# A change to a kernel

A Trainium2 kernel in raw Bass. Each change is traced through the code before it is run; then its result is given, and at the end why.

## The inputs

The reference program's inputs, by name, type and shape:

~~~text
x: float32 [32, 128, 128]
ctx_1024: float32 [32, 77, 128]
g_xattn: float32 [1]
g_ffn: float32 [1]
L0_xattn_w_q: float32 [128, 128]
L0_xattn_w_k: float32 [128, 128]
L0_xattn_w_v: float32 [128, 128]
L0_xattn_w_o: float32 [128, 128]
L0_ffn_sW1: float32 [1, 128, 512]
L0_ffn_sb1: float32 [1, 512]
L0_ffn_sW2: float32 [1, 512, 128]
L0_ffn_sb2: float32 [1, 128]
L0_ffn_rW1: float32 [15, 128, 256]
L0_ffn_rb1: float32 [15, 256]
L0_ffn_rW2: float32 [15, 256, 128]
L0_ffn_rb2: float32 [15, 128]
L0_ffn_gW: float32 [128, 15]
L0_ffn_gb: float32 [15]
~~~

## The kernel

This version passes the check below. Parts that the changes do not touch are left out, as marked.

~~~python
import math
from contextlib import ExitStack
import concourse.bass as bass
from concourse import mybir
P = 128
F32 = mybir.dt.float32
F32R = mybir.dt.float32r
I32 = mybir.dt.int32
U32 = mybir.dt.uint32
ALU = mybir.AluOpType
ACT = mybir.ActivationFunctionType
AX = mybir.AxisListType
EPS = 1e-5
def flamingo_kernel(nc, x, ctxT, g_xattn, g_ffn, wqT, wkT, wvT, woT, w1_chunks, b1_cols, sW2, packs, sb2,
                    gW, gb, ident, masks, picks, consts, out):
    B, S, D = x.shape
    KP = ctxT.shape[1] // B
    KV = KP - 1
    H, DK = 16, 8
    HQ = 4
    HG = H // HQ
    GR = HQ * DK
    KS = 3 * GR
    KT = KS + HQ
    QIN, KIN = 4 * 16, 3 * 16
    GB = 4
    NG = B // GB
    GT = GB * S
    GK = GB * KP
    EP = gW.shape[1]
    E = EP - 1
    NCH = w1_chunks.shape[1]
    CR, CS = 2, 4
    K = 3
    SCALE = float(DK) ** -0.5
    HALF = NG // 2
    BT = HALF * GT
    BLK = 256
    BC = BLK // P
    NB = BT * K // BLK + E - 1
    NU = 2 * NB
    NW = -(-NB // 3)
    NX = NY = 4
    AREA = 4096
    SPARE = (E - 1) * AREA + BT + 2 * BLK
    HALF_ROWS = (E + 1) * AREA
    WPK = packs.shape[2]
    VP = 64
    ROUTE = 13
    PIECES = -(-NCH // 4)
    TABLE_AT = HALF * GB + 9
    xd = nc.dram_tensor("rows_by_expert", [2 * HALF_ROWS, D], F32)
    qd = nc.dram_tensor("q_split", [2, P, 2, GT], F32)
    kd = nc.dram_tensor("k_split", [2, P, 2, HQ * GK], F32)
    yd = [nc.dram_tensor(f"outs_by_block{h}", [NB * BLK, D], F32) for h in range(2)]
    with ExitStack() as ctx:
        def sb(name, shape, dt=F32):
            return ctx.enter_context(nc.sbuf_tensor(name, shape, dt))
        def sem(name):
            return ctx.enter_context(nc.semaphore(name))
# ... lines 61 to 72 left out
        after = con[:, 0:P]
# ... lines 74 to 77 left out
        before = con[:, at + 3 * E:at + 4 * E]
# ... lines 79 to 157 left out
        GBACK = GB * K * D
# ... lines 159 to 163 left out
        psum = ctx.enter_context(nc.psum_tensor("psum", [P, 8, 512], F32))
# ... lines 165 to 180 left out
        w_raw_next = [sem(f"w_raw{r}_next") for r in range(2)]
        rows_in = [sem(f"rows{r}_in") for r in range(NX)]
        pack_in = [sem(f"pack{r}_in") for r in range(NX)]
        rows_out = [sem(f"rows{r}_out") for r in range(NY)]
        back_in = [sem(f"back{j}_in") for j in range(NG - 1)]
        last_in = [sem(f"last{k}_in") for k in range(K)]
# ... lines 187 to 239 left out
        x2_hi_ready = sem("x2_hi_ready")
        x2_lo_ready = sem("x2_lo_ready")
        lg_done = sem("lg_done")
        soft_exp = sem("soft_exp")
        route_step = sem("route_step")
        rank_done = sem("rank_done")
# ... lines 246 to 280 left out
        MOE_IN = 6 * 16
        def front_bank(g, j):
            return psum[:, (5, 6, 7, 4)[j] if g == 0 else j if g == 1 else 5, :]
        def rank_ps(r):
            return psum[:, 6 if r < NG - 2 else 5, 256:256 + GB * EP]
        def logit_ps(r):
            return psum[:, 6 if r < NG - 2 else 5, 320:320 + GB * EP]
        table_ps = psum[:, 5, 384:512]
        def loads_of(g):
            return g // 2 + g % 2
        @block.sync
        def _(sp):
            def load_x(g):
                sp.dma_start(x_all[:, g * GB:(g + 1) * GB, :], x[g * GB:(g + 1) * GB, :, :].rearrange("b t d -> t b d")).then_inc(x_in[g], 16)
            def load_ctx(g):
                if g >= 2:
                    sp.wait_ge(v_done, g - 1)
                sp.dma_start(ctx_buf[:, g % 2, :], ctxT[:, g * GK:(g + 1) * GK]).then_inc(ctx_in[g % 2], 16)
# ... lines 299 to 306 left out
            def first_k(b):
                sp.wait_ge(k_sent, 16)
                for r, m in enumerate((0, 0, 1)):
                    sp.dma_start(k_heads[r * GR:(r + 1) * GR, 0, :, b].bitcast(F32).rearrange("p g h k -> p g (h k)"),
                                 kd[0].rearrange("(g p) m c -> m p g c", g=HG)[m, :, :, b * HQ * KP:(b + 1) * HQ * KP]).then_inc(k0_in[b], 16)
# ... lines 312 to 326 left out
            def zero_q(g, done):
                ends = P if g < 2 else KT
                sp.dma_start(q_stack[KS:ends, g % 2].bitcast(F32).rearrange("p g (b s) -> p (g b) s", b=GB), zero_rows[KS:ends, :].bitcast(F32).unsqueeze(1).broadcast_to([ends - KS, HG * GB, S])
                             ).then_inc(done, 16)
            def first_q(b):
                sp.wait_ge(q_sent, 16)
                for r, m in enumerate((0, 1, 0)):
                    sp.dma_start(q_stack[r * GR:(r + 1) * GR, 0, :, b * S:(b + 1) * S].bitcast(F32), qd[0].rearrange("(g p) m t -> m p g t", g=HG)[m, :, :, b * S:(b + 1) * S]
                                 ).then_inc(q0_in[b], 16)
# ... lines 336 to 343 left out
            def load_w1(p):
                ends = min(p * 4 + 4, NCH)
                sp.dma_start(w_raw[:, p % 2, 0:ends - p * 4, :], w1_chunks[:, p * 4:ends, :]).then_inc(w_raw_in[p % 2], 16)
            def pad_rows(h, e):
                row = sp.value_load(pad_row[0:1, h * E + e:h * E + e + 1], min_val=0, max_val=2 * HALF_ROWS - BLK)
                sp.dma_start(xd[bass.ds(row, BLK), :].rearrange("(p c) d -> p (c d)", c=BC), zeros[:, 0:BC * D]).then_inc(pads_in[h], 16)
# ... lines 350 to 412 left out
            for t in range(B):
# ... lines 414 to 427 left out
                if t == 27 or t == 29:
                    sp.wait_ge(pads_ready, 1)
                    for e in range(E // 2) if t == 27 else range(E // 2, E):
                        pad_rows(0, e)
            for u in range(NX):
                load_rows(u)
                load_pack(u)
            def store_rows(u):
                half, v = divmod(u, NB)
                sp.wait_ge(y_ready, u + 1)
                sp.dma_start(yd[half][v * BLK:(v + 1) * BLK, :].rearrange("(p c) d -> p c d", c=BC), y_rows[u % NY]).then_inc(rows_out[u % NY], 16)
# ... lines 439 to 453 left out
        def _(pool):
# ... lines 455 to 464 left out
            def pow1(g):
                pool.wait_ge(ln1_step, 3 * g + 3)
                if g >= 1:
                    pool.wait_ge(xn_ready, g * GB)
                nc.gpsimd.tensor_tensor(rstd1[:], var1[:], half_pow[:], ALU.pow).then_inc(ln1_rstd, 1)
            def pow2(r):
                pool.wait_ge(ln2_step, 2 * r + 2)
                if r >= 1:
                    pool.wait_ge(xn2_ready, r * GB)
                nc.gpsimd.tensor_tensor(rstd2[:], var2[:], half_pow[:], ALU.pow).then_inc(ln2_rstd, 1)
# ... lines 475 to 544 left out
            def pow_logits(r):
                pool.wait_ge(route_step, r * ROUTE + 4)
                nc.gpsimd.tensor_tensor(expd[:], euler[:].unsqueeze(2).broadcast_to([P, GB, E + K]), shifted[:], ALU.pow).then_inc(soft_exp, 1)
            later = [(NG - 3, m) for m in range(1, GB * K)] + [(r, m) for r in (NG - 2, NG - 1) for m in range(GB * K)]
# ... lines 549 to 567 left out
        def _(act):
            def lead_k(g):
                act.wait_ge(k_done, g + 1)
                if g >= 1:
                    act.wait_ge(k_masks_done, g)
                nc.scalar.activation(k_parts[:, 0, :], front_bank(g, 0)[:, 0:GK], ACT.Copy).then_inc(k_hi_ready, 1)
            def xT_leaves(g):
                act.wait_ge(xT_done, g + 1)
                nc.scalar.activation(xnT[:], front_bank(g, 1), ACT.Copy).then_inc(xT_out, 1)
            def lead_q(g):
                act.wait_ge(q_done, g + 1)
                if g >= 1:
                    act.wait_ge(q_sent, g * 16)
                nc.scalar.activation(q_parts[:, 0, :], front_bank(g, 2), ACT.Copy).then_inc(q_hi_ready, 1)
# ... lines 582 to 588 left out
            def apply2(r, first, end):
                act.wait_ge(shift2_ready, r + 1)
                for b in range(first, end):
                    ins = nc.scalar.activation(xn2_all[:, r * GB + b, :], x_all[:, r * GB + b, :], ACT.Identity, bias=shift2[:, b:b + 1], scale=rstd2[:, b:b + 1])
                ins.then_inc(xn2_ready, end - first)
            def lead_x2(r):
                act.wait_ge(x2T_done, r + 1)
                nc.scalar.activation(x2_hi[:], psum[:, 5, :], ACT.Copy).then_inc(x2_hi_ready, 1)
            def exp_logits(r):
                act.wait_ge(route_step, r * ROUTE + 4)
                nc.scalar.activation(expd[:], shifted[:], ACT.Exp).then_inc(soft_exp, 1)
            def max_rows(n):
                act.wait_ge(mT_done, n + 1)
                b, u = n % GB, n // GB % 2
                nc.scalar.activation(q_stack[KS:KT, u, :, b * S:(b + 1) * S], m_ps.rearrange("h (g s) -> h g s", g=HG), ACT.Copy).then_inc(m_ready, 1)
# ... lines 604 to 610 left out
            def oT_leaves(n):
                act.wait_ge(av_done, n + 1)
                if n >= 2:
                    act.wait_ge(t1_done, n - 1)
                nc.scalar.activation(oT[:, n % 2, :], a_ps[:, 0:2 * S], ACT.Copy).then_inc(oT_ready, 1)
            def onT_leaves(n):
                act.wait_ge(t2_done, n + 1)
                if n >= 2:
                    act.wait_ge(wo_done, n - 1)
                nc.scalar.activation(onT[:, n % 2, :], onT_ps, ACT.Copy).then_inc(onT_ready, 1)
            def lead_w1(p):
                chunks = slice(p * 4, min(p * 4 + 4, NCH))
                act.wait_ge(w_raw_in[p % 2] if p < 2 else w_raw_next[p % 2], max(p // 2, 1) * 16)
                nc.scalar.activation(w1[:, 0, chunks, :], w_raw[:, p % 2, 0:chunks.stop - p * 4, :], ACT.Copy).then_inc(w1_lead, 1)
            act.wait_ge(w_in, 6 * 16)
            nc.scalar.activation(ident_r[:], ident_sb[:], ACT.Copy).then_inc(id_ready, 1)
            lead_k(0)
            apply1(0, 0, GB)
            xT_leaves(0)
            lead_q(0)
            lead_k(1)
            act.wait_ge(picks_in, 16)
            nc.scalar.activation(k_heads[KS:P, 1].rearrange("p g b h k -> p g (b h k)"), picks_raw.unsqueeze(1).broadcast_to([P - KS, HG, HQ * GK]),
                                 ACT.Copy).then_inc(picks_ready[1], 1)
            apply1(1, 0, GB)
            xT_leaves(1)
            lead_q(1)
            act.wait_ge(gate_in, 32)
            nc.scalar.activation(tanh_g[:], gates[:], ACT.Tanh).then_inc(tanh_done, 1)
            for t in range(B):
                g, o = divmod(t, GB)
                ahead = g + 2 < NG
                max_rows(t)
                if t >= 2:
                    onT_leaves(t - 2)
                if o == 1 and ahead:
                    xT_leaves(g + 2)
                exps(t, 0)
                exps(t, 1)
                if t >= 1:
                    oT_leaves(t - 1)
                if o == 0 and ahead:
                    apply1(g + 2, 0, 2)
                if o == 3 and 1 <= g < NG:
                    apply2(g - 1, 2, GB)
                exps(t, 2)
                exps(t, 3)
                if o == 0 and ahead:
                    apply1(g + 2, 2, GB)
                if o == 1 and ahead:
                    lead_q(g + 2)
                if o == 1 and g >= 2:
                    exp_logits(g - 2)
                if o == 2 and ahead:
                    lead_k(g + 2)
                if o == 2 and 1 <= g < NG:
                    apply2(g - 1, 0, 2)
                if o == 3 and g >= 1:
                    lead_x2(g - 1)
                if t % 3 == 2 and t // 3 < PIECES:
                    lead_w1(t // 3)
            def lead_rows(u):
                act.wait_ge(turned, u + 1)
                if u >= 2:
                    act.wait_ge(l1_done, (u - 1) * CR)
                nc.scalar.activation(xs_hi[u % 2], psum[:, u % 2, 0:BLK], ACT.Copy).then_inc(xs_hi_ready, 1)
            def gelu(u):
                if u >= 2:
                    act.wait_ge(l2_done, u - 1)
                act.wait_ge(pack_in[u % NX], (u // NX + 1) * 16)
                for c in range(CR):
                    act.wait_ge(l1_done, u * CR + c + 1)
                    nc.scalar.activation(hid[u % 2][:, c, :], psum[:, 2 + c, 0:BLK], ACT.Gelu,
                                         bias=pack_now[u % NX][:, WPK - CR + c:WPK - CR + c + 1]).then_inc(gelu_done, 1)
            def pad_rows(h, e):
                row = act.value_load(pad_row[0:1, h * E + e:h * E + e + 1], min_val=0, max_val=2 * HALF_ROWS - BLK)
                act.dma_start(xd[bass.ds(row, BLK), :].rearrange("(p c) d -> p (c d)", c=BC), zeros[:, 0:BC * D]).then_inc(pads_in[h], 16)
            act.wait_ge(tanh_done, 1)
            nc.scalar.activation(gelu_probe[:], tanh_g[:], ACT.Gelu)
            lead_rows(0)
            lead_rows(1)
            onT_leaves(B - 2)
            oT_leaves(B - 1)
            for u in range(NU):
                gelu(u)
                if u == 0:
                    onT_leaves(B - 1)
                if 3 <= u < 5:
                    apply2(NG - 1, (u - 3) * 2, (u - 2) * 2)
                if u == 6:
                    lead_x2(NG - 1)
                if u == 19:
                    act.wait_ge(pads_ready, 2)
                if 19 <= u < 19 + E:
                    pad_rows(1, u - 19)
                if u + 2 < NU:
                    lead_rows(u + 2)
            def lead_shared(j):
                act.wait_ge(s_turned, j + 1)
                if j >= 2:
                    act.wait_ge(s_l1, (j - 1) * CS)
                nc.scalar.activation(s_hi[j % 2], psum[:, j % 2, :], ACT.Copy).then_inc(s_hi_ready, 1)
            def gelu_shared(j):
                if j >= 2:
                    act.wait_ge(s_l2, j - 1)
                elif j == 1:
                    act.wait_ge(l2_done, NU)
                    for r in range(NY):
                        act.wait_ge(rows_out[r], 16 * len(range(r, NU, NY)))
                for c in range(CS):
                    act.wait_ge(s_l1, j * CS + c + 1)
                    nc.scalar.activation(hid_s[j % 2][:, c, :], psum[:, (2, 3, 5, 7)[c], :], ACT.Gelu, bias=b1c[:, c:c + 1]).then_inc(s_gelu, 1)
            lead_shared(0)
            lead_shared(1)
            for j in range(NG):
                gelu_shared(j)
                if j + 2 < NG:
                    lead_shared(j + 2)
        @block.vector
        def _(dve):
            def tile(n):
                return x_all[:, n, :]
            def stats1_of(g):
                dve.wait_ge(x_in[g], 16)
                for b in range(GB):
                    ins = nc.vector.bn_stats(stats1[:, b, :], tile(g * GB + b))
                ins.then_inc(ln1_step, 1)
            def var1_of(g):
                dve.wait_ge(ln1_step, 3 * g + 1)
                for b in range(GB):
                    ins = nc.vector.bn_aggr(mv1[:, b, :], stats1[:, b, :])
                ins.then_inc(ln1_step, 1)
                dve.wait_ge(ln1_step, 3 * g + 2)
                nc.vector.tensor_scalar(var1[:], mv1[:, :, 1:2].rearrange("p b a -> p (b a)"), EPS, None, ALU.add).then_inc(ln1_step, 1)
            def shift1_of(g):
                dve.wait_ge(ln1_rstd, g + 1)
                if g >= 1:
                    dve.wait_ge(xn_ready, g * GB)
                nc.vector.scalar_tensor_tensor(shift1[:], mv1[:, :, 0:1].rearrange("p b a -> p (b a)"), -1.0, rstd1[:], ALU.mult, ALU.mult).then_inc(shift1_ready, 1)
            def trail_k(g):
                dve.wait_ge(k_hi_ready, g + 1)
                nc.vector.tensor_tensor(k_parts[:, 1, :], front_bank(g, 0)[:, 0:GK], k_parts[:, 0, :].bitcast(F32), ALU.subtract).then_inc(k_lo_ready, 1)
            def trail_q(g):
                dve.wait_ge(q_hi_ready, g + 1)
                nc.vector.tensor_tensor(q_parts[:, 1, :], front_bank(g, 2), q_parts[:, 0, :].bitcast(F32), ALU.subtract).then_inc(q_lo_ready, 1)
            def v_leaves(g):
                dve.wait_ge(v_done, g + 1)
                if g >= 2:
                    dve.wait_ge(av_done, (g - 1) * GB)
                nc.vector.tensor_copy(v_pad[0:KV, g % 2, :].rearrange("k (h c) -> k h c", c=VP // 2)[:, :, 0:DK],
                                      front_bank(g, 3)[0:KV, :].rearrange("k (h d) -> k h d", d=DK)).then_inc(v_out, 1)
            def maxima(n, hg):
                if hg == 0 and n >= 2:
                    dve.wait_ge(mT_done, n - 1)
                dve.wait_ge(s_done, n * HG + hg + 1)
                nc.vector.tensor_reduce(max_cols[:, n % 2, hg * HQ:(hg + 1) * HQ],
                                        s_ps[hg % 2][:, 0:HQ * KP].rearrange("q (h k) -> q h k", h=HQ), AX.X, ALU.max).then_inc(max_done, 1)
            def invert(n):
                dve.wait_ge(t1_done, n + 1)
                nc.vector.reciprocal(r_den[:], t_heads[:, :, 2 * DK:2 * DK + 2]).then_inc(r_ready, 1)
            def normalise(n):
                dve.wait_ge(r_ready, n + 1)
                if n >= 2:
                    dve.wait_ge(t2_done, n - 1)
                nc.vector.tensor_tensor(on[:, n % 2, :].rearrange("q (s h d) -> q s h d", h=2, d=DK),
                                        t_heads[:, :, 0:2 * DK].rearrange("q s (h d) -> q s h d", d=DK),
                                        r_den[:].unsqueeze(3).broadcast_to([P, H // 2, 2, DK]), ALU.mult).then_inc(on_ready, 1)
            def residual(n):
                dve.wait_ge(wo_done, n + 1)
                nc.vector.scalar_tensor_tensor(tile(n), y_ps, tanh_g[:, 0:1], tile(n), ALU.mult, ALU.add).then_inc(x1_done, 1)
            def stats2_of(n):
                dve.wait_ge(x1_done, n + 1)
                nc.vector.bn_stats(stats2[:, n % (2 * GB), :], tile(n)).then_inc(stats2_done, 1)
            def var2_of(r):
                dve.wait_ge(stats2_done, (r + 1) * GB)
                for b in range(GB):
                    ins = nc.vector.bn_aggr(mv2[:, b, :], stats2[:, r % 2 * GB + b, :])
                ins.then_inc(ln2_step, 1)
                dve.wait_ge(ln2_step, 2 * r + 1)
                nc.vector.tensor_scalar(var2[:], mv2[:, :, 1:2].rearrange("p b a -> p (b a)"), EPS, None, ALU.add).then_inc(ln2_step, 1)
            def shift2_of(r):
                dve.wait_ge(ln2_rstd, r + 1)
                if r >= 1:
                    dve.wait_ge(xn2_ready, r * GB)
                nc.vector.scalar_tensor_tensor(shift2[:], mv2[:, :, 0:1].rearrange("p b a -> p (b a)"), -1.0, rstd2[:], ALU.mult, ALU.mult).then_inc(shift2_ready, 1)
            def trail_x2(r):
                dve.wait_ge(x2_hi_ready, r + 1)
                nc.vector.tensor_tensor(x2_lo[:], psum[:, 5, :], x2_hi[:].bitcast(F32), ALU.subtract).then_inc(x2_lo_ready, 1)
            def add_bias(r):
                dve.wait_ge(lg_done, r + 1)
                nc.vector.tensor_tensor(logits[:], logit_ps(r).rearrange("p (b e) -> p b e", b=GB)[:, :, 0:E],
                                        gb_bc[:].unsqueeze(1).broadcast_to([P, GB, E]), ALU.add).then_inc(route_step, 1)
            def choose(r):
                largest(r)
                indices(r)
            def largest(r):
                dve.wait_ge(route_step, r * ROUTE + 1)
                for b in range(GB):
                    ins = nc.vector.max(top[:, b, :], logits[:, b, :])
                ins.then_inc(route_step, 1)
            def indices(r):
                done = r * ROUTE
                dve.wait_ge(route_step, done + 2)
                for b in range(GB):
                    ins = nc.vector.max_index(top_at[:, r, b, :], top[:, b, :], logits[:, b, :])
                ins.then_inc(route_step, 1)
                nc.vector.tensor_tensor(shifted[:, :, 0:E], logits[:], top[:, :, 0:1].broadcast_to([P, GB, E]), ALU.subtract)
                nc.vector.tensor_tensor(shifted[:, :, E:E + K], top[:, :, 0:K], top[:, :, 0:1].broadcast_to([P, GB, K]), ALU.subtract).then_inc(route_step, 1)
            def place(r):
                mark(r)
                weigh(r)
            def mark(r):
                done = r * ROUTE
                dve.wait_ge(route_step, done + 4)
                nc.vector.tensor_tensor(picked[:], expert_iota.unsqueeze(1).unsqueeze(1).broadcast_to([P, GB, K, E]),
                                        top_at[:, r, :, 0:K].unsqueeze(3).broadcast_to([P, GB, K, E]), ALU.is_equal).then_inc(route_step, 1)
                dve.wait_ge(route_step, done + 5)
                with nc.allow_low_precision(reason="zeros and ones"):
                    nc.vector.tensor_reduce(chosen[:, r % 2, :, 0:E], picked[:].rearrange("p b k e -> p b e k"), AX.X, ALU.add).then_inc(route_step, 1)
            def weigh(r):
                done = r * ROUTE
                dve.wait_ge(route_step, done + 6)
                dve.wait_ge(soft_exp, r + 1)
                nc.vector.tensor_reduce(total[:], expd[:, :, 0:E], AX.X, ALU.add).then_inc(route_step, 1)
                dve.wait_ge(route_step, done + 7)
                nc.vector.reciprocal(inverse[:], total[:]).then_inc(route_step, 1)
                nc.vector.tensor_reduce(chosen_sum[:], chosen[:, r % 2].bitcast(F32).rearrange("p b e -> p e b"), AX.X, ALU.add).then_inc(route_step, 1)
                dve.wait_ge(route_step, done + 9)
                nc.vector.scalar_tensor_tensor(gate_of[:, r * GB:(r + 1) * GB, :], expd[:, :, E:E + K], tanh_g[:, 1:2],
                                               inverse[:].unsqueeze(2).broadcast_to([P, GB, K]), ALU.mult, ALU.mult).then_inc(route_step, 1)
                if r % HALF == 0:
                    nc.vector.tensor_copy(seen[:, r + 1, :], chosen_sum[:]).then_inc(route_step, 1)
                else:
                    nc.vector.tensor_tensor(seen[:, r + 1, :], seen[:, r, :].bitcast(F32), chosen_sum[:], ALU.add).then_inc(route_step, 1)
            def add_base_row(r):
                dve.wait_ge(rank_done, r + 1)
                nc.vector.tensor_tensor(rank[:], rank_ps(r).rearrange("p (b e) -> p b e", b=GB)[:, :, 0:E],
                                        expert_base[r // HALF].unsqueeze(1).broadcast_to([P, GB, E]), ALU.add).then_inc(route_step, 1)
            def rows(r):
                done = r * ROUTE
                dve.wait_ge(route_step, done + 12)
                nc.vector.tensor_tensor(placed[:], picked[:], rank[:].unsqueeze(2).broadcast_to([P, GB, K, E]), ALU.mult).then_inc(route_step, 1)
                dve.wait_ge(route_step, done + 13)
                with nc.allow_low_precision(reason="whole numbers"):
                    nc.vector.tensor_reduce(row_of[:, r, :].rearrange("p (b k) -> p b k", b=GB), placed[:], AX.X, ALU.add).then_inc(rows_placed, 1)
            def table(h, step):
                ps = table_ps
                cols = slice(h * 3 * NW, (h + 1) * 3 * NW)
                if step == 0:
                    dve.wait_ge(counted, h + 1)
                    nc.vector.tensor_tensor(pad_row[:, h * E:(h + 1) * E], ps[0:1, 16:16 + E], expert_base[h][0:1, :], ALU.add).then_inc(pads_ready, 1)
                    nc.vector.tensor_copy(counts[:], ps[0:EP, 0:2]).then_inc(counts_out, 1)
                elif step == 1:
                    dve.wait_ge(expanded, h + 1)
                    nc.vector.tensor_scalar(filled[:], ps[:, 2:4], block_floor, None, ALU.is_gt).then_inc(filled_out, 1)
                elif step == 2:
                    dve.wait_ge(slotted, h + 1)
                    nc.vector.tensor_copy(slot_of[:], ps[:, 4:5]).then_inc(slot_out, 1)
                    dve.wait_ge(slot_out, h + 1)
                    nc.vector.tensor_scalar(block_at[:], slot_iota, slot_of[:, 0:1], filled[:, 0:1], ALU.is_equal, ALU.mult).then_inc(at_ready, 1)
                else:
                    dve.wait_ge(table_done, h + 1)
                    nc.vector.tensor_scalar(block_code[:], ps[0:1, 32:32 + 3 * NW], float(SPARE // BLK), None, ALU.add).then_inc(code_step, 1)
                    dve.wait_ge(code_step, 2 * h + 1)
                    by_word = block_code[:].rearrange("a (w k) -> a w k", k=3)
                    nc.vector.scalar_tensor_tensor(block_pair[:], by_word[:, :, 1], 256.0, by_word[:, :, 0], ALU.mult, ALU.add).then_inc(code_step, 1)
                    dve.wait_ge(code_step, 2 * h + 2)
                    nc.vector.scalar_tensor_tensor(block_words[:, h * NW:(h + 1) * NW], by_word[:, :, 2], 65536.0, block_pair[:], ALU.mult, ALU.add
                                                   ).then_inc(table_ready, 1)
                    nc.vector.tensor_scalar(block_expert[:, cols], ps[0:1, 72:72 + 3 * NW], float(E - 1), None, ALU.add).then_inc(table_ready, 1)
                    nc.vector.scalar_tensor_tensor(moved[:, h, :], ps[:, 112:112 + E], float(BLK), expert_base[h], ALU.mult, ALU.subtract).then_inc(table_ready, 1)
            def trail_rows(u):
                dve.wait_ge(xs_hi_ready, u + 1)
                nc.vector.tensor_tensor(xs_lo[u % 2], psum[:, u % 2, 0:BLK], xs_hi[u % 2].bitcast(F32), ALU.subtract).then_inc(xs_lo_ready, 1)
# ... lines 885 to 921 left out
            for t in range(B):
# ... lines 923 to 935 left out
                if o == 3 and g >= 2:
                    rows(g - 2)
                if t in (TABLE_AT, TABLE_AT + 1):
                    table(0, (t - TABLE_AT) * 2)
                if t >= 2:
                    residual(t - 2)
# ... lines 942 to 947 left out
                    invert(t - 1)
                    normalise(t - 1)
                if o == 0 and 1 <= g < NG - 1:
                    v_leaves(g + 1)
                if o == 1 and ahead:
                    trail_q(g + 2)
                if o == 2 and ahead:
                    trail_k(g + 2)
                if t >= 2:
                    stats2_of(t - 2)
                if o == 3 and g >= 1:
                    trail_x2(g - 1)
                if o == 3 and g + 3 < NG:
                    stats1_of(g + 3)
                    var1_of(g + 3)
                if t >= B - NX + 1:
                    stage(t - (B - NX + 1))
                if o == 0 and g >= 2:
                    add_bias(g - 2)
                if o == 2 and g >= 2:
                    add_base_row(g - 2)
                if t in (TABLE_AT, TABLE_AT + 1):
                    table(0, (t - TABLE_AT) * 2 + 1)
                if t == 3:
                    dve.wait_ge(moe_in, MOE_IN)
                    nc.vector.tensor_copy(after_r[:], after)
                    nc.vector.tensor_copy(gw_parts[:, 0, :], gw_sb[:]).then_inc(small_split, 1)
                    dve.wait_ge(small_split, 1)
                    nc.vector.tensor_tensor(gw_parts[:, 1, :], gw_sb[:], gw_parts[:, 0, :].bitcast(F32), ALU.subtract).then_inc(small_split, 1)
                    nc.vector.tensor_scalar(sb2_bc[:], sb2_bc[:], tanh_g[:, 1:2], None, ALU.mult).then_inc(sb2_scaled, 1)
            def back_rows(step):
                half, part = divmod(step, 8)
                quarter, part = divmod(part, 4)
                groups = slice(half * HALF + quarter * HALF // 2, half * HALF + (quarter + 1) * HALF // 2)
                shape = [P, GB * HALF // 2, K, E]
                dve.wait_ge(table_ready, half * 3 + 3)
                if step > 0:
                    dve.wait_ge(back_step, step)
                if part == 0:
                    ins = nc.vector.tensor_tensor(where[:], expert_iota.unsqueeze(1).unsqueeze(1).broadcast_to(shape),
                                                  top_at[:, groups, :, 0:K].rearrange("p j b k -> p (j b) k").unsqueeze(3).broadcast_to(shape), ALU.is_equal)
                elif part == 1:
                    ins = nc.vector.tensor_tensor(where[:], where[:], moved[:, half, :].unsqueeze(1).unsqueeze(1).broadcast_to(shape), ALU.mult)
                elif part == 2:
                    ins = nc.vector.tensor_reduce(move[:], where[:], AX.X, ALU.add)
                else:
                    ins = nc.vector.tensor_tensor(back_row[:, groups, :].rearrange("p j (b k) -> p (j b) k", b=GB),
                                                  row_of[:, groups, :].rearrange("p j (b k) -> p (j b) k", b=GB), move[:], ALU.add)
                ins.then_inc(back_step, 1)
            def add_base(j):
                dve.wait_ge(xn2_ready, (j + 1) * GB)
                dve.wait_ge(sb2_scaled, 1)
                group = x_all[:, j * GB:(j + 1) * GB, :]
                nc.vector.tensor_tensor(group, group, sb2_bc[:].unsqueeze(1).broadcast_to([P, GB, D]), ALU.add).then_inc(base_added, 1)
            def combine(j, k):
                if j < NG - 1:
                    dve.wait_ge(back_in[j], GB * K * 16)
                else:
                    dve.wait_ge(last_in[k], GB * 16)
                if k == 0:
                    dve.wait_ge(s_added, j + 1)
                else:
                    dve.wait_ge(combined, j * K + k)
                for b in range(GB):
                    t = j * GB + b
                    ins = nc.vector.scalar_tensor_tensor(x_all[:, t, :], back[j][:, k * GB + b, :], gate_of[:, t, k:k + 1], x_all[:, t, :],
                                                         ALU.mult, ALU.add)
                ins.then_inc(combined, 1)
            trail_rows(0)
            trail_rows(1)
            residual(B - 2)
            stats2_of(B - 2)
            add_bias(NG - 2)
            choose(NG - 2)
            invert(B - 1)
            normalise(B - 1)
            for u in range(NU):
                if u + 2 < NU:
                    trail_rows(u + 2)
                if u + NX - 1 < NU:
                    stage(u + NX - 1)
                rows_result(u)
                if u == 0:
                    residual(B - 1)
                    stats2_of(B - 1)
                if u == 1:
                    var2_of(NG - 1)
                if u == 2:
                    shift2_of(NG - 1)
                    mark(NG - 2)
                if u == 3:
                    weigh(NG - 2)
                if u == 4:
                    add_base_row(NG - 2)
                if u == 5:
                    rows(NG - 2)
                if u == 6:
                    trail_x2(NG - 1)
                if u == 9:
                    add_bias(NG - 1)
                    largest(NG - 1)
                if u == 10:
                    indices(NG - 1)
                if u == 12:
                    mark(NG - 1)
                if u == 13:
                    weigh(NG - 1)
                if u == 15:
                    add_base_row(NG - 1)
                    rows(NG - 1)
                if 17 <= u < 21:
                    table(1, u - 17)
                if 21 <= u < 21 + 8:
                    back_rows(u - 21)
                if 29 <= u < 29 + NG:
                    add_base(u - 29)
                if NB + 1 <= u < NB + 9:
                    back_rows(u - NB + 7)
            def trail_shared(j):
                dve.wait_ge(s_hi_ready, j + 1)
                nc.vector.tensor_tensor(s_lo[j % 2], psum[:, j % 2, :], s_hi[j % 2].bitcast(F32), ALU.subtract).then_inc(s_lo_ready, 1)
            def add_shared(j):
                dve.wait_ge(s_l2, j + 1)
                if j >= 1:
                    dve.wait_ge(s_added, j)
                group = slice(j * GB, (j + 1) * GB)
                nc.vector.tensor_tensor(mixed, psum[:, 4 + j % 2 * 2, :].rearrange("p (b d) -> p b d", b=GB), xn2_all[:, group, :], ALU.add).then_inc(s_mixed, 1)
                dve.wait_ge(s_mixed, j + 1)
                if j == 0:
                    dve.wait_ge(base_added, NG)
                nc.vector.scalar_tensor_tensor(x_all[:, group, :], mixed, tanh_g[:, 1:2], x_all[:, group, :], ALU.mult, ALU.add).then_inc(s_added, 1)
            trail_shared(0)
            trail_shared(1)
            for j in range(NG):
                if j + 2 < NG:
                    trail_shared(j + 2)
                add_shared(j)
                for i in ((0,), (1,), (), (2,), (3,), (), (), (4, 5, 6, 7))[j]:
                    for k in range(K):
                        combine(i, k)
        @block.tensor
        def _(pe):
            def front_k(g):
                pe.wait_ge(ctx_in[g % 2], (g // 2 + 1) * 16)
                if g >= 2:
                    pe.wait_ge(q_lo_ready, g + 1)
                nc.tensor.matmul(front_bank(g, 0)[:, 0:GK], w_kT[:], ctx_buf[:, g % 2, :], start=True, stop=True).then_inc(k_done, 1)
            def front_x(g):
                pe.wait_ge(xn_ready, (g + 1) * GB)
                if g == 2:
                    pe.wait_ge(k_lo_ready, 1)
                elif g >= 3:
                    pe.wait_ge(v_out, g)
                for b in range(GB):
                    ins = nc.tensor.transpose(front_bank(g, 1)[:, b * S:(b + 1) * S], xn[:, b, :], ident_sb[:])
                ins.then_inc(xT_done, 1)
            def front_q(g):
                pe.wait_ge(xT_out, g + 1)
                nc.tensor.matmul(front_bank(g, 2), w_qT[:], xnT[:], start=True, stop=True).then_inc(q_done, 1)
            def front_v(g):
                if g == 2:
                    pe.wait_ge(k_lo_ready, g + 1)
                elif g >= 3:
                    pe.wait_ge(x2_lo_ready, g - 2)
                for b in range(GB):
                    ins = nc.tensor.matmul(front_bank(g, 3)[0:KV, b * P:(b + 1) * P], ctx_buf[:, g % 2, b * KP:b * KP + KV], w_vT[:],
                                           start=True, stop=True)
                ins.then_inc(v_done, 1)
            def scores(n, hg):
                b, g = n % GB, n // GB
                if b == 0 and hg == 0:
                    if g < 2:
                        pe.wait_ge(picks_ready[g], 1)
                    if g == 0:
                        pe.wait_ge(q_zero_in, 16)
                        pe.wait_ge(k_lo_ready, 2)
                        pe.wait_ge(xT_out, 2)
                    else:
                        pe.wait_ge(k_in[g % 2], loads_of(g) * KIN)
                        pe.wait_ge(q_in[g % 2], loads_of(g) * QIN)
                if g == 0 and hg == 0:
                    pe.wait_ge(k0_in[b], KIN)
                    pe.wait_ge(q0_in[b], KIN)
                if n * HG + hg >= 2:
                    pe.wait_ge(max_done, n * HG + hg - 1)
                nc.tensor.matmul(s_ps[hg % 2][:, 0:HQ * KP].rearrange("q (h k) -> q h k", h=HQ), q_stack[:, g % 2, hg, b * S:(b + 1) * S],
                                 k_heads[:, g % 2, hg, b], start=True, stop=True).then_inc(s_done, 1)
            def turn_max(n):
                pe.wait_ge(max_done, n * HG + HG)
                if n == 0:
                    pe.wait_ge(v_out, 1)
                else:
                    pe.wait_ge(m_ready, n)
                for hg in range(HG):
                    ins = nc.tensor.matmul(m_ps[:, hg * S:(hg + 1) * S], max_cols[:, n % 2, hg * HQ:(hg + 1) * HQ], ident_r[:], start=True, stop=True)
                ins.then_inc(mT_done, 1)
            def scores_t(n, hg):
                b, g = n % GB, n // GB
                if n == 0 and hg == 0:
                    pe.wait_ge(q_lo_ready, 2)
                    pe.wait_ge(v_out, 2)
                if hg == 0:
                    pe.wait_ge(m_ready, n + 1)
                if n * HG + hg >= 2:
                    pe.wait_ge(exp_done, n * HG + hg - 1)
                for hh in range(HQ):
# ... lines 1154 to 1179 left out
            def turn_on(n):
                pe.wait_ge(on_ready, n + 1)
                nc.tensor.transpose(onT_ps, on[:, n % 2, :], ident_sb[:]).then_inc(t2_done, 1)
            def project(n):
                pe.wait_ge(onT_ready, n + 1)
                nc.tensor.matmul(y_ps, onT[:, n % 2, :], w_oT[:], start=True, stop=True).then_inc(wo_done, 1)
            def turn_x2(r):
                pe.wait_ge(xn2_ready, (r + 1) * GB)
                if r + 3 < NG:
                    pe.wait_ge(k_lo_ready, r + 4)
                elif r + 3 == NG:
                    pe.wait_ge(table_ready, 3)
                else:
                    pe.wait_ge(x2_lo_ready, r)
                for b in range(GB):
                    ins = nc.tensor.transpose(psum[:, 5, b * S:(b + 1) * S], xn2_all[:, r * GB + b, :], ident_sb[:])
                ins.then_inc(x2T_done, 1)
            def token_logits(r):
                pe.wait_ge(x2_lo_ready, r + 1)
                if r >= 1:
                    pe.wait_ge(route_step, (r - 1) * ROUTE + 1)
                for b in range(GB):
                    ps = logit_ps(r)[:, b * EP:(b + 1) * EP]
                    tokens = slice(b * S, (b + 1) * S)
                    nc.tensor.matmul(ps, x2_hi[:, tokens], gw_parts[:, 0, :], start=True, stop=False)
                    nc.tensor.matmul(ps, x2_hi[:, tokens], gw_parts[:, 1, :], start=False, stop=False)
                    ins = nc.tensor.matmul(ps, x2_lo[:, tokens], gw_parts[:, 0, :], start=False, stop=True)
                ins.then_inc(lg_done, 1)
            def ranks(r):
                if r >= 1:
                    pe.wait_ge(route_step, (r - 1) * ROUTE + 12)
                pe.wait_ge(route_step, r * ROUTE + 6)
                of = chosen[:, r % 2].rearrange("p b e -> p (b e)")
                ps = rank_ps(r)
                nc.tensor.matmul(ps, after_r[:], of, start=True, stop=False, skip_group_check=True)
                if r % HALF:
                    nc.tensor.matmul(ps.rearrange("p (b e) -> p b e", b=GB), ones_r[:],
                                     seen[:, r, :].unsqueeze(1).broadcast_to([P, GB, EP]), start=False, stop=False, skip_group_check=True)
                for b in range(1, GB):
                    ins = nc.tensor.matmul(ps[:, b * EP:GB * EP], ones_r[:], of[:, 0:(GB - b) * EP], start=False, stop=b == GB - 1, skip_group_check=True)
                ins.then_inc(rank_done, 1)
            def table(h, step):
                ps = table_ps
                if step == 0:
                    pe.wait_ge(route_step, (HALF * (h + 1) - 1) * ROUTE + 12)
                    nc.tensor.matmul(ps[0:2, 16:16 + EP], ones_r[:, 0:2], seen[:, (h + 1) * HALF, :], start=True, stop=True)
                    nc.tensor.matmul(ps[0:EP, 0:2], seen[:, (h + 1) * HALF, :], ones_r[:, 0:2], start=True, stop=True).then_inc(counted, 1)
                elif step == 1:
                    pe.wait_ge(counts_out, h + 1)
                    nc.tensor.matmul(ps[:, 2:4], expert_rows, counts[:], start=True, stop=True).then_inc(expanded, 1)
                elif step == 2:
                    pe.wait_ge(filled_out, h + 1)
                    nc.tensor.matmul(ps[:, 4:6], after, filled[:], start=True, stop=True).then_inc(slotted, 1)
                else:
                    pe.wait_ge(at_ready, h + 1)
                    nc.tensor.matmul(ps[0:1, 32:32 + 3 * NW], row_vals, block_at[:], start=True, stop=True)
                    nc.tensor.matmul(ps[0:1, 72:72 + 3 * NW], expert_vals, block_at[:], start=True, stop=True)
                    nc.tensor.matmul(ps[:, 112:112 + E], filled[:, 0:1].broadcast_to([P, P]), before, start=True, stop=True).then_inc(table_done, 1)
# ... lines 1238 to 1249 left out
            def turn_rows(u):
                pe.wait_ge(rows_in[u % NX], (u // NX + 1) * 16)
                if u >= 2:
                    pe.wait_ge(xs_lo_ready, u - 1)
                for c in range(BC):
                    ins = nc.tensor.transpose(psum[:, u % 2, c * P:(c + 1) * P], x_rows[u % NX][:, c, :], ident_sb[:])
                ins.then_inc(turned, 1)
            def layer1(u):
                pe.wait_ge(xs_lo_ready, u + 1)
                pe.wait_ge(staged, u + 1)
                for c in range(CR):
                    if u >= 1:
                        pe.wait_ge(gelu_done, (u - 1) * CR + c + 1)
                    ps = psum[:, 2 + c, 0:BLK]
                    nc.tensor.matmul(ps, w1_now[u % NX][:, 0, c, :], xs_hi[u % 2], start=True, stop=False)
                    nc.tensor.matmul(ps, w1_now[u % NX][:, 0, c, :], xs_lo[u % 2], start=False, stop=False)
                    nc.tensor.matmul(ps, w1_now[u % NX][:, 1, c, :], xs_hi[u % 2], start=False, stop=True).then_inc(l1_done, 1)
            def layer2(u):
                pe.wait_ge(gelu_done, (u + 1) * CR)
                if u >= 2:
                    pe.wait_ge(y_ready, u - 1)
                for b in range(BC):
                    for c in range(CR):
                        ins = nc.tensor.matmul(psum[:, 4 + u % 2 * 2, b * P:(b + 1) * P], hid[u % 2][:, c, b * P:(b + 1) * P],
                                               pack_now[u % NX][:, c * P:(c + 1) * P], start=c == 0, stop=c == CR - 1)
                ins.then_inc(l2_done, 1)
            for t in range(B):
                g, o = divmod(t, GB)
                ahead = g + 2 < NG
                turn_max(t)
                if t + 1 < B:
                    scores(t + 1, 0)
                    scores(t + 1, 1)
                if t >= 2:
                    turn_on(t - 2)
                if o == 1 and ahead:
                    front_x(g + 2)
                if t == TABLE_AT:
                    pe.wait_ge(v_out, NG)
                if t in (TABLE_AT, TABLE_AT + 1):
                    table(0, (t - TABLE_AT) * 2)
                scores_t(t, 0)
                scores_t(t, 1)
                if o == 1 and g >= 2:
                    pe.wait_ge(route_step, (g - 2) * ROUTE + 1)
                if o == 3 and g >= 2:
                    pe.wait_ge(route_step, (g - 2) * ROUTE + 12)
                if t >= 1:
                    values(t - 1)
                if t >= 2:
                    project(t - 2)
                if t + 1 < B:
                    scores(t + 1, 2)
                    scores(t + 1, 3)
                scores_t(t, 2)
                scores_t(t, 3)
                if t >= 1:
                    turn_o(t - 1)
                if o == 0 and 1 <= g < NG - 1:
                    front_v(g + 1)
                if o == 0 and g >= 2:
                    pe.wait_ge(small_split, 2)
                    token_logits(g - 2)
                if o == 1 and ahead:
                    front_q(g + 2)
                if o == 2 and ahead:
                    front_k(g + 2)
                if o == 2 and g >= 2:
                    if g == 2:
                        pe.wait_ge(zeroed, 2)
                    ranks(g - 2)
                if o == 3 and g >= 1:
                    turn_x2(g - 1)
                if t in (TABLE_AT, TABLE_AT + 1):
                    table(0, (t - TABLE_AT) * 2 + 1)
            turn_rows(0)
            turn_rows(1)
            turn_on(B - 2)
            values(B - 1)
            project(B - 2)
            token_logits(NG - 2)
            layer1(0)
            turn_o(B - 1)
            for u in range(NU):
                if u + 2 < NU:
                    turn_rows(u + 2)
                if u + 1 < NU:
                    layer1(u + 1)
                if u == 0:
                    turn_on(B - 1)
                layer2(u)
                if u == 0:
                    project(B - 1)
                if u == 4:
                    ranks(NG - 2)
                if u == 5:
                    pe.wait_ge(route_step, (NG - 2) * ROUTE + 12)
                    turn_x2(NG - 1)
                if u == 8:
                    token_logits(NG - 1)
                if u == 14:
                    ranks(NG - 1)
                if 16 <= u < 20:
                    table(1, u - 16)
            def turn_shared(j):
                if j >= 2:
                    pe.wait_ge(s_lo_ready, j - 1)
                for b in range(GB):
                    ins = nc.tensor.transpose(psum[:, j % 2, b * S:(b + 1) * S], xn2_all[:, j * GB + b, :], ident_sb[:])
                ins.then_inc(s_turned, 1)
            def layer1_shared(j):
                pe.wait_ge(s_lo_ready, j + 1)
                for c in range(CS):
                    if j >= 1:
                        pe.wait_ge(s_gelu, (j - 1) * CS + c + 1)
                    elif c < CR:
                        pe.wait_ge(gelu_done, NU * CR)
                    ps = psum[:, (2, 3, 5, 7)[c], :]
                    nc.tensor.matmul(ps, w1[:, 0, c, :], s_hi[j % 2], start=True, stop=False)
                    nc.tensor.matmul(ps, w1[:, 0, c, :], s_lo[j % 2], start=False, stop=False)
                    nc.tensor.matmul(ps, w1[:, 1, c, :], s_hi[j % 2], start=False, stop=True).then_inc(s_l1, 1)
            def layer2_shared(j):
                pe.wait_ge(s_gelu, (j + 1) * CS)
                if j >= 2:
                    pe.wait_ge(s_mixed, j - 1)
                else:
                    pe.wait_ge(y_ready, NU)
                for b in range(GB):
                    for c in range(CS):
                        ins = nc.tensor.matmul(psum[:, 4 + j % 2 * 2, b * P:(b + 1) * P], hid_s[j % 2][:, c, b * P:(b + 1) * P],
                                               w2_shared[:, c, :], start=c == 0, stop=c == CS - 1)
                ins.then_inc(s_l2, 1)
            turn_shared(0)
            turn_shared(1)
            layer1_shared(0)
            for j in range(NG):
                if j + 2 < NG:
                    turn_shared(j + 2)
                if j + 1 < NG:
                    layer1_shared(j + 1)
                layer2_shared(j)
_INS = ["x", "ctxT", "g_xattn", "g_ffn", "wqT", "wkT", "wvT", "woT", "w1_chunks", "b1_cols", "sW2", "packs", "sb2",
        "gW", "gb", "ident", "masks", "picks", "consts"]
def kernel(**inputs):
    import numpy as np
    import concourse.bacc as bacc
    from concourse.bass_utils import run_bass_kernel_spmd
    data = {k.replace("L0_xattn_", "").replace("L0_ffn_", ""): np.asarray(v) for k, v in inputs.items()}
    ctx = data.pop("ctx_1024")
    ctx = np.concatenate([ctx, ctx[:, -1:]], axis=1)
    data["ctxT"] = ctx.transpose(2, 0, 1).reshape(ctx.shape[2], -1)
    for n in "qkvo":
        data[f"w{n}T"] = data.pop(f"w_{n}").T
    d = data["sW1"].shape[1]
    experts = data["gW"].shape[1]
    data["w1_chunks"] = np.concatenate([w.reshape(len(w), d, -1, P).transpose(1, 0, 2, 3).reshape(d, -1, P) for w in (data["sW1"], data["rW1"])], axis=1)
    data["sW2"] = data["sW2"].reshape(-1, d)
    data["b1_cols"] = np.concatenate([b.reshape(-1, P) for b in (data["sb1"], data["rb1"])]).T
    w2 = data["rW2"].reshape(experts, 2, P, d).transpose(0, 2, 1, 3).reshape(experts, P, 2 * d)
    b2 = np.broadcast_to(data["rb2"][:, None, :], (experts, P, d))
    b1 = data["rb1"].reshape(experts, 2, P).transpose(0, 2, 1)
    data["packs"] = np.concatenate([w2, b2, b1], axis=2)
    data["packs"] = np.concatenate([data["packs"], np.zeros_like(data["packs"][:1])])
    data["ident"] = np.eye(P, dtype=np.float32)
    rows = np.arange(P)
    heads = np.arange(4)[None]
    data["masks"] = (rows[:, None] // 8 % 4 == heads).astype(np.float32)
    data["picks"] = np.tile(np.repeat(-1.0 * (rows[:32, None] == heads), ctx.shape[1], axis=1), 4).astype(np.float32)
    data["gW"] = np.concatenate([data["gW"], np.zeros((d, 1), np.float32)], axis=1)
    half = data["x"].shape[0] * data["x"].shape[1] // 2
    size = 256
    per = half // size
    blocks = -(-(half * 3 // size + experts - 1) // 3) * 3
    real = rows < experts * per
    after = rows[:, None] < rows[None]
    expert_rows = (rows[:, None] == rows[None] // per) & real[None] & (rows[:, None] < experts)
    iota = np.broadcast_to(np.arange(experts), (P, experts))
    before = rows[:, None] // per < np.arange(experts)[None]
    floor = np.where(real, rows % per * size, 1 << 24)
    area = 4096
    vals = (rows // per * area + rows % per * size - ((experts - 1) * area + half + 2 * size)) // size
    slots = np.broadcast_to(np.arange(blocks), (P, blocks))
    data["consts"] = np.concatenate([after, expert_rows, iota, iota * area, (iota + experts + 1) * area, before,
                                     np.stack([floor, vals, rows // per - (experts - 1)], axis=1), slots], axis=1).astype(np.float32)
    nc = bacc.Bacc("TRN2", target_bir_lowering=False, num_devices=1)
    arrays, args = {}, []
    for name in _INS:
        a = np.ascontiguousarray(data[name])
        arrays[f"in_{name}"] = a
        args.append(nc.dram_tensor(f"in_{name}", a.shape, mybir.dt.from_np(a.dtype), kind="ExternalInput").ap())
    shape = data["x"].shape
    args.append(nc.dram_tensor("out_0", shape, F32, kind="ExternalOutput").ap())
    flamingo_kernel(nc, *args)
    r = run_bass_kernel_spmd(nc, [arrays], core_ids=[0])
    return r.results[0]["out_0"]
~~~

## The check

Each version is built for the chip and then run in the instruction-level simulator with its race detector on. The run must end, and the outputs must be finite and agree with the reference within bounds. A version can fail by a data race, a semaphore race, a deadlock, NaN or inf, wrong values, a read of memory that it has not written, or a refusal by the build. The simulator fills memory that was never written with NaN and refuses most reads of bytes that still belong to an earlier tile.

## Change 1, to the kernel above

~~~diff
--- before.py
+++ after.py
@@ -699,10 +699,10 @@
                     apply2(NG - 1, (u - 3) * 2, (u - 2) * 2)
                 if u == 6:
                     lead_x2(NG - 1)
-                if u == 19:
+                if u == 20:
                     act.wait_ge(pads_ready, 2)
-                if 19 <= u < 19 + E:
-                    pad_rows(1, u - 19)
+                if 20 <= u < 20 + E:
+                    pad_rows(1, u - 20)
                 if u + 2 < NU:
                     lead_rows(u + 2)
             def lead_shared(j):
@@ -1035,14 +1035,14 @@
                 if u == 2:
                     shift2_of(NG - 1)
                     mark(NG - 2)
-                if u == 3:
+                if u == 5:
                     weigh(NG - 2)
-                if u == 4:
-                    add_base_row(NG - 2)
-                if u == 5:
-                    rows(NG - 2)
                 if u == 6:
                     trail_x2(NG - 1)
+                if u == 7:
+                    add_base_row(NG - 2)
+                if u == 8:
+                    rows(NG - 2)
                 if u == 9:
                     add_bias(NG - 1)
                     largest(NG - 1)
@@ -1050,17 +1050,18 @@
                     indices(NG - 1)
                 if u == 12:
                     mark(NG - 1)
-                if u == 13:
+                if u == 15:
                     weigh(NG - 1)
-                if u == 15:
+                if u == 17:
                     add_base_row(NG - 1)
                     rows(NG - 1)
-                if 17 <= u < 21:
-                    table(1, u - 17)
-                if 21 <= u < 21 + 8:
-                    back_rows(u - 21)
-                if 29 <= u < 29 + NG:
-                    add_base(u - 29)
+                if 19 <= u < 23:
+                    table(1, u - 19)
+                if 23 <= u < 23 + 8:
+                    back_rows(u - 23)
+                if 31 <= u < 33:
+                    for j in range((u - 31) * 4, (u - 30) * 4):
+                        add_base(j)
                 if NB + 1 <= u < NB + 9:
                     back_rows(u - NB + 7)
             def trail_shared(j):
@@ -1340,17 +1341,18 @@
                 layer2(u)
                 if u == 0:
                     project(B - 1)
-                if u == 4:
+                if u == 5:
+                    pe.wait_ge(route_step, (NG - 2) * ROUTE + 1)
+                    turn_x2(NG - 1)
+                if u == 7:
                     ranks(NG - 2)
-                if u == 5:
+                if u == 8:
                     pe.wait_ge(route_step, (NG - 2) * ROUTE + 12)
-                    turn_x2(NG - 1)
-                if u == 8:
                     token_logits(NG - 1)
-                if u == 14:
+                if u == 16:
                     ranks(NG - 1)
-                if 16 <= u < 20:
-                    table(1, u - 16)
+                if 18 <= u < 22:
+                    table(1, u - 18)
             def turn_shared(j):
                 if j >= 2:
                     pe.wait_ge(s_lo_ready, j - 1)
~~~

### Trace

1. The diff, in order.
- ACT loop: the `pads_ready >= 2` wait and `pad_rows(1, ·)` move from u=19.. to u=20.. (`pad_row`, `xd`, `pads_in[1]`).
- DVE: `weigh(6)` moves u=3→5, `add_base_row(6)` 4→7, `rows(6)` 5→8. `trail_x2(7)` stays at u=6. These touch `route_step`, `rank`, `placed`, `row_of` and bank 5.
- DVE: `weigh(7)` moves 13→15, `add_base_row(7)` and `rows(7)` 15→17, `table(1, ·)` 17→19, `back_rows` 21→23. `add_base` goes from one call per trip at 29..36 to four per trip at 31 and 32.
- PE: `turn_x2(7)` stays at u=5, but its preceding wait drops from `route_step >= (NG-2)*ROUTE+12` to `+1`. `ranks(6)` moves 4→7, the `+12` wait moves to u=8 before `token_logits(7)`, `ranks(7)` moves 14→16, `table(1, ·)` 16→18.

2. Constants. The tuple indexed by `[j]` in the last loop has eight entries, so NG=8, B=32 and HALF=4. BT is 4·512=2048, and NB is 24+E−1. `rank_ps(6)` is bank 5 from column 256, and `logit_ps(6)` is bank 5 from column 320. `turn_x2` fills bank 5, columns 0 to 511.

3. `route_step` for r=6 (base 78). `add_bias` gives 79, `largest` 80, `indices` 81 and 82, `mark` 83 and 84, `weigh` 85 to 89, `add_base_row` 90, `rows` 91. In the new DVE order `mark(6)` is at u=2, `weigh(6)` at 5, `add_base_row(6)` at 7, `rows(6)` at 8, and `add_bias(7)` at 9 gives 92. The counting order is kept, so no threshold changes its meaning.

4. `turn_x2(7)` at u=5. Does it overwrite logits still unread? It waits for 79, which `add_bias(6)` raises after reading `logit_ps(6)`. It also waits `x2_lo_ready >= 7` and `xn2_ready >= 32`; ACT supplies the latter at u=3 and 4. `ranks(6)` has not yet written, so the reduced wait is sufficient here. This closes.

5. `ranks(6)` at u=7. Bank 5 now holds the transposed x2 of group 7, with two readers: `lead_x2(7)` on ACT at u=6 and `trail_x2(7)` on DVE at u=6 (`psum[:, 5, :]` minus `x2_hi`). Is `ranks(6)` ordered after both? Its own waits are `route_step >= 5*13+12 = 77` and `route_step >= 84`. The second is met by `mark(6)` at DVE u=2. Neither names `x2_hi_ready` or `x2_lo_ready`, so any order must come from earlier PE waits.

6. The ACT reader. At PE u=7, `layer1(8)` waits `gelu_done >= 7*2+c+1`, that is 15 and 16, which are the increments of `gelu(7)`. That runs on ACT after `lead_x2(7)` in the u=6 body. The PSUM page of the Trainium skill states that the ScalarE queue is strict FIFO. This reader is covered.

7. The DVE reader. The PE waits up to `ranks(6)` that DVE supplies are as follows.
- `turn_rows(9)`: `xs_lo_ready >= 8`, from `trail_rows(7)` at DVE u=5.
- `layer1(8)`: `xs_lo_ready >= 9`, from `trail_rows(8)`, the first action of DVE u=6; and `staged >= 9`, from `stage(8)` at DVE u=5, as `stage(u + NX - 1)` gives.
- `layer2(7)`: `y_ready >= 6`, from `rows_result(5)` at DVE u=5.
DVE u=6 then runs `trail_rows(8)`, `stage(9)`, `rows_result(6)`, and only then `trail_x2(7)`. Every DVE signal needed by PE therefore precedes `trail_x2(7)`.

8. Could an indirect path help? `gelu(7)` waits `l2_done >= 6`, `pack_in[3]` and `l1_done`, none of which DVE raises after `trail_x2(7)`. `lead_rows(8)` waits `turned` and `l1_done`. The row load for unit 9 is in left-out lines; the printed stores wait `y_ready`, and even one for unit 5 or 6 would be raised before `trail_x2(7)`. The next DVE signals after `trail_x2(7)` are `x2_lo_ready` 8, `xs_lo_ready` 10, `staged` 11 and `y_ready` 8, and no printed wait on PE through u=7 asks for any of them. `x2_lo_ready >= 8` is first asked for by `token_logits(7)` at u=8, one trip too late.

9. Consequence. If DVE is slow in `stage(9)` or `rows_result(6)`, PE writes columns 256 onward of bank 5 while or before `trail_x2(7)` reads all 512. Those are overlapping bytes in one bank. The Trainium skill's PSUM page says TensorE writes and VectorE accesses to one bank and quadrant must be kept apart by semaphore, and that the hardware does not arbitrate. In the old order `ranks(6)` ended and was read (the `+12` wait) before `turn_x2(7)` wrote, and that wait protected the bank. The new order needs protection in the opposite direction, and no printed line provides it.

10. `token_logits(7)` at u=8 waits for 90, from `add_base_row(6)` at DVE u=7, which waits `rank_done >= 7` from PE u=7. DVE u=7 also needs `turn_rows(9)` and `layer2(7)`, both already issued at PE u=7. No cycle. The 90 also protects the rank columns.

11. Later r=7 work. `ranks(7)` at u=16 waits for 97 (`mark(7)`, DVE u=12), after `add_bias(7)`, and `token_logits(7)` has already waited for the x2 readers. `add_base_row(7)` and `rows(7)` at u=17 follow it. `table(1,0)` on PE at u=18 waits 7·13+12=103, raised at DVE u=17. PE steps at 18..21 and DVE steps at 19..22 keep a lag of one trip, with `layer2(u)` issued before each PE step, so there is no cycle.

12. ACT pads. `pads_ready` reaches 2 at DVE u=19, which needs PE u=18 and `layer2(19)`. ACT asks after `gelu(20)`, as late as before relative to the table. The last pad is E−1 trips on, and the half-1 row loads start at unit NB=23+E, beyond it; their waits lie in left-out `load_rows`.

13. `back_rows` steps 0..7 run at u=23..30, before the second set from NB+1. `add_base` at u=31 and 32 covers j=0..7 exactly once, so `base_added` still reaches 8. This closes.

14. Weighing. Timing will often put `trail_x2(7)` ahead, since PE still has `layer1(8)` and `layer2(7)` to finish; as nothing printed orders the pair, finite wrong values are less probable than a report of unordered access. Deadlock and count faults were not found. The forecast is a data race on PSUM bank 5 between `ranks(6)` at PE u=7 and `trail_x2(7)` at DVE u=6.

Verdict before the run: it fails with a data race (chance of passing: 9 in 100).

### Result

The version failed with a data race.

~~~text
PsumBankConflict: PSUM bank conflict (core 0): DVE READ(psum) and the earlier PE WRITE(psum) both use PSUM bank 5, partitions 0-31, and nothing orders them: the earlier instruction is PE instruction #1750 and engine DVE is only synchronized with PE instructions through #1733.
Prior Instruction I-11005 :  PE Matmult out=[dt.float32@psum_set+2864:[[4096, 128], [1, 16]]] in=[dt.float32r@chosen_set:[[128, 128], [1, 16]], dt.float32r@ones_r_set:[[128, 128], [1, 128]]] start_tensor_calc=False stop_tensor_calc=True tile_size=(128, 128) tile_position=(0, 0)  update:S[rank_done]++1
Current Instruction I-6446 : DVE TensorTensor wait:S[x2_hi_ready]>=8 out=[dt.float32r@x2_lo_set:[[512, 128], [1, 512]]] in=[dt.float32@psum_set+2560:[[4096, 128], [1, 512]], dt.float32@x2_hi_set:[[512, 128], [1, 512]]] op=AluOpType.subtract  update:S[x2_lo_ready]++1
~~~

## Trying a fix

Steps 5, 7 and 9 found it: PE #1750 is the last write of `ranks(6)` into bank 5, DVE's `x2_hi_ready >= 8` read is `trail_x2(7)`, and DVE is ordered only through #1733. PE needs `x2_lo_ready >= NG` before those writes.

~~~diff
--- before.py
+++ after.py
@@ -1346,4 +1346,5 @@
                     turn_x2(NG - 1)
                 if u == 7:
+                    pe.wait_ge(x2_lo_ready, NG)
                     ranks(NG - 2)
                 if u == 8:
~~~

The eighth `x2_lo_ready` increment completes the DVE read and follows the ACT read through `x2_hi_ready`, so both precede `ranks(6)`. It needs only `turn_rows(8)`, `layer2(6)` and `turn_x2(7)`, all issued before PE u=7, so no cycle appears. Later bank 5 writers keep their waits. What remains is a second fault in the left-out row loads or `pool` work after the later half-1 steps. Chance of passing: 86 in 100.

The patched version passed the check.

The run confirms that the added wait orders the pair the check reported; the patched version was not run on a chip. The patch cures the fault and keeps the new order; `ranks(6)`, and what PE issues after it, such as `turn_rows(10)`, now wait for `trail_x2(7)`. The forecast's "It needs only" is false: `layer1(6)` feeds `gelu(6)` and `lead_rows(8)`, and `stage(9)` is left out, so its needs were guessed. No other printed place needs mending.

## Why change 1 failed

The rule, from the Trainium skill's PSUM page: accesses by two engines to one bank and quadrant need a semaphore between them, and the hardware does not arbitrate.

In the passing kernel `ranks(6)` came first, and the `+ 12` wait before `turn_x2` kept its read by `add_base_row(6)` apart from the overwrite; `trail_x2(7)` followed `turn_x2(7)`, and so `ranks(6)`, through `x2T_done` and `x2_hi_ready`.

A chip could raise the collision or give a wrong `x2_lo` (not run).

The trace in hindsight. The forecast was right. Step 7 decided it, with step 8 closing the indirect paths. One remark in step 12 is false: ACT does not ask for `pads_ready` "as late as before relative to the table". It asked at u=19 for `table(1, 0)` at DVE u=17, and now asks at u=20 for u=19, one trip less of slack; the semaphore still orders the pair, so the verdict is untouched. The message confirms the DVE pair; it does not name the ACT reader, which step 6 had covered. The patched version, with one added wait, passed, so the doubts of steps 10 to 13 about cycles, counts and pads are settled for the simulator. Step 7 leaned on left-out `stage` and `rows_result` for `staged` and `y_ready`, and step 8 on left-out `load_rows`. The remark in step 14 on which engine usually comes first was a guess, and the message goes against it for this run, since it gives the PE write as the earlier access.

To carry over. When two writers of one PSUM bank swap order on TensorE, list the readers of the one now first and find, for each, a wait ahead of the second writer that only that reader, a later compute instruction of its engine, or something that has waited for one of these can meet.
